# A change to a kernel

A Trainium2 kernel in raw Bass. Each change is traced through the code before it is run; then its result is given, and at the end why.

## The inputs

From the reference program:

~~~python
kernel_name = 'mk_decoder_postln_d2_seqx_r8_bf7d46'
~~~

The reference program's inputs, by name, type and shape:

~~~text
x: float32 [32, 128, 128]
ctx_1024: float32 [32, 128, 128]
fside_BxSx4_0: float32 [32, 128, 4]
L0_attn_Wq: float32 [128, 128]
L0_attn_bq: float32 [128]
L0_attn_Wk: float32 [32, 128]
L0_attn_bk: float32 [32]
L0_attn_Wv: float32 [32, 128]
L0_attn_bv: float32 [32]
L0_attn_Wo: float32 [128, 128]
L0_attn_bo: float32 [128]
L0_xattn_Wq: float32 [128, 1024]
L0_xattn_Wk: float32 [128, 1024]
L0_xattn_Wv: float32 [128, 1024]
L0_xattn_Wo: float32 [1024, 128]
L0_ffn_switch_w: float32 [128, 8]
L0_ffn_switch_b: float32 [8]
L0_ffn_w1: float32 [8, 128, 512]
L0_ffn_b1: float32 [8, 512]
L0_ffn_w2: float32 [8, 512, 128]
L0_ffn_b2: float32 [8, 128]
L1_attn_w_qkv: float32 [3072, 128]
L1_attn_w_out: float32 [128, 1024]
L1_attn_b_out: float32 [128]
L1_xattn_Wq: float32 [1024, 128]
L1_xattn_bq: float32 [1024]
L1_xattn_Wk: float32 [1024, 128]
L1_xattn_bk: float32 [1024]
L1_xattn_Wv: float32 [1024, 128]
L1_xattn_bv: float32 [1024]
L1_xattn_Wo: float32 [128, 1024]
L1_xattn_bo: float32 [128]
L1_xattn_Wg: float32 [16, 8]
L1_xattn_bg: float32 [16]
L1_ffn_router_w: float32 [128, 8]
L1_ffn_router_b: float32 [8]
L1_ffn_w1: float32 [8, 128, 512]
L1_ffn_b1: float32 [8, 512]
L1_ffn_w2: float32 [8, 512, 128]
L1_ffn_b2: float32 [8, 128]
~~~

## The kernel

This version passes the check below. Parts that the changes do not touch are left out, as marked.

~~~python
from contextlib import ExitStack
import numpy as np
import concourse.bass as bass
# ... lines 4 to 9 stand in the diff
NB = 32
S = 128
D = 128
H = 16
G = 4
HG = H // G
E = 8
F = 512
FC = F // 128
TB = 512
NT = NB * S // TB
TT = TB // S
EPS = 1e-5
CLIP = 1e-6
NEG = -1e30
TWO_PI_HI = 6.28125
TWO_PI_LO = 2 * np.pi - 6.28125
MAGIC = 1.5 * 2.0 ** 23
ANGLE_MAX = 3.1415925
class Core:
    def __init__(self, nc, stack, dram):
        self.nc = nc
        self.stack = stack
        self.dram = dram
        self.sems = []
        self.started = nc.alloc_semaphore("started")
        self.x_all = self.sb("x_all", [128, NB * D])
        self.xT_all = self.sb("xT_all", [128, NB * S])
        self.logits_all = self.sb("logits_all", [128, NB * E])
        self.ident = self.sb("ident", [128, 128])
        self.half_power = self.sb("half_power", [128, 4])
        self.eps_tile = self.sb("eps_tile", [128, 4])
        self.zeros = self.sb("zeros", [128, 1])
        self.half = self.sb("half", [128, 1])
        self.dve_mark = self.sb("dve_mark", [128, 1])
    def sb(self, name, shape, dt=F32, stack=None):
        return (stack or self.stack).enter_context(self.nc.sbuf_tensor(name, shape, dt))
    def ps(self, name, stack, shape=(128, 512), dt=F32):
        return stack.enter_context(self.nc.psum_tensor(name, list(shape), dt))
    def sem(self, name):
        handle = self.nc.alloc_semaphore(name)
        self.sems.append(handle)
        return handle
    def wait_apart(self, v, sem, value):
        v.wait_ge(sem, value)
        v.tensor_copy(self.dve_mark[:, :], self.eps_tile[:, 0:1])
    def end_phase(self):
        self.nc.clear_and_free_semaphores(self.sems)
        self.nc.all_engine_barrier()
        self.sems = []
def loads(n, b, par):
    return 8 * n * (b - par + 2)
def in_pairs(eng, batch, drain):
    batch(0, 0, 0, True)
    batch(1, 1, 1, True)
    with eng.Fori(0, NB // 2 - 2) as i:
        first = 2 * i + 2
        batch(first, 0, 2, True)
        batch(first + 1, 1, 2, True)
# ... lines 69 to 79 stand in the diff
    nc = core.nc
    s_consts = core.sem("consts_loaded")
    with nc.Block() as block:
        @block.sync
        def _(sp):
            sp.dma_start(core.ident[:, :], core.dram["identity"]).then_inc(s_consts, 16)
            sp.wait_ge(s_consts, 16)
        @block.gpsimd
        def _(pool):
            pool.memset(core.half_power[:, :], -0.5)
            pool.memset(core.zeros[:, :], 0.0)
            pool.memset(core.half[:, :], 0.5)
            pool.memset(core.eps_tile[:, :], EPS).then_inc(core.started, 1)
            pool.wait_ge(core.started, 1)
class Geometry:
    NJ = 8
    PB = NB // 2
    K = 64
    def __init__(self, core, st, emb):
        sb = lambda n, shape: core.sb("geo_" + n, shape, stack=st)
        NJ, PB = self.NJ, self.PB
        W = self.W = 2 * NJ * S
        self.dram, self.emb = core.dram, emb
        self.lo = sb("lo", [128, PB * S])
        self.hi = sb("hi", [128, PB * S])
        self.size = sb("size", [128, PB * S])
        self.lo_j = sb("lo_j", [128, PB * NJ])
        self.hi_j = sb("hi_j", [128, PB * NJ])
        self.size_j = sb("size_j", [128, PB * NJ])
        self.magic = sb("magic", [128, 2])
        self.quarter = sb("quarter", [128, 1])
        self.pos = sb("pos", [128, W])
        self.turns = sb("turns", [128, W])
        self.feat = sb("feat", [128, 2, W])
        self.s_in = core.sem("geo_boxes_loaded")
        self.s_pre = core.sem("geo_prepared")
        self.s_prelog = core.sem("geo_log_sizes")
        self.s_d = core.sem("geo_distance_step")
        self.s_dist = core.sem("geo_distance_ready")
        self.s_a = core.sem("geo_log_step")
        self.s_turns = core.sem("geo_turns_ready")
        self.s_r = core.sem("geo_reduce_step")
        self.s_angle = core.sem("geo_angle_ready")
        self.s_abs = core.sem("geo_abs_ready")
        self.s_feat = core.sem("geo_features_ready")
        self.s_out = core.sem("geo_stored")
    def load(self, sp):
        boxes = self.dram["boxesT"].rearrange("(i a) c n -> a c i n", a=2)
        for kind in range(2):
            for a in range(2):
                for co in range(2):
                    p = 64 * kind + 32 * a + 16 * co
                    for t, side in ((self.lo, 0), (self.hi, 1)):
                        sp.dma_start(t[p:p + 16, :].rearrange("p (b n) -> p b n", b=self.PB),
                                     broadcast_rows(boxes[a, 2 * side + co], 16)).then_inc(self.s_in, 16)
        sp.dma_start(self.lo_j[:, :], self.dram["boxes_lo_j"]).then_inc(self.s_in, 16)
        sp.dma_start(self.hi_j[:, :], self.dram["boxes_hi_j"]).then_inc(self.s_in, 16)
    def store(self, sp):
        with sp.Fori(0, NT) as q:
            sp.wait_ge(self.s_feat, q + 1)
            for c in range(2):
                for trig in range(2):
                    sp.dma_start(self.emb[bass.ds(2 * q + c, 1), trig, :, :].rearrange("a p n -> p (a n)"),
                                 self.feat[:, trig, c * self.NJ * S:(c + 1) * self.NJ * S])\
                        .then_inc(self.s_out, 16)
        sp.wait_ge(self.s_out, 64 * NT)
    def sizes(self, v):
        v.wait_ge(self.s_in, 16 * 18)
        v.memset(self.magic[:, 0:1], MAGIC)
        v.memset(self.magic[:, 1:2], -MAGIC)
        v.memset(self.quarter[:, :], float(np.pi / 2))
        v.tensor_tensor(self.size[:, :], self.hi[:, :], self.lo[:, :], ALU.subtract)
        v.tensor_tensor(self.size_j[:, :], self.hi_j[:, :], self.lo_j[:, :], ALU.subtract)\
            .then_inc(self.s_pre, 1)
        v.wait_ge(self.s_pre, 1)
        v.tensor_scalar(self.size[:, :], self.size[:, :], 1.0, None, ALU.add)
        v.tensor_scalar(self.size_j[:, :], self.size_j[:, :], 1.0, None, ALU.add).then_inc(self.s_pre, 1)
    def centres(self, v):
        K, lo, hi, lo_j, hi_j = self.K, self.lo, self.hi, self.lo_j, self.hi_j
        v.tensor_tensor(lo[0:K, :], lo[0:K, :], hi[0:K, :], ALU.add)
# ... lines 160 to 169 left out
    def grid(self, t, q, rows):
        return t[0:rows, bass.ts(q, 2 * S)].rearrange("p (c a n) -> p c a n", c=2, a=1)\
            .broadcast_to([rows, 2, self.NJ, S])
    def distance(self, v, q):
        NJ, K = self.NJ, self.K
        t = self.pos[:, :].rearrange("p (c n m) -> p c n m", c=2, n=NJ)
        if isinstance(q, int) and q == 0:
# ... lines 177 to 180 left out
        cols = self.lo_j[:, bass.ts(q, 2 * NJ)].rearrange("p (c n a) -> p c n a", c=2, a=1)\
            .broadcast_to([128, 2, NJ, S])
        v.tensor_tensor(t, self.grid(self.lo, q, 128), cols, ALU.subtract).then_inc(self.s_d, 1)
# ... lines 184 to 195 left out
    def turn(self, act, q):
        act.wait_ge(self.s_a, 3 * q + 1)
        act.activation(self.pos[:, :], self.pos[:, :], ACT.Copy, scale=100.0).then_inc(self.s_a, 1)
# ... lines 199 to 215 left out
    def sine(self, act, q):
        act.wait_ge(self.s_angle, q + 1)
        if not (isinstance(q, int) and q == 0):
# ... lines 219 to 226 left out
    def beside_act(self, act, i, e):
        first = isinstance(i, int) and i == 0
# ... lines 229 to 243 left out
    def beside_dve(self, v, i, e):
        first = isinstance(i, int) and i == 0
# ... lines 246 to 255 left out
    def last_act(self, act):
        self.whole(act, NT - 1)
        self.sine(act, NT - 1)
        self.absolute(act)
        self.cosine(act, NT - 1)
class Tail:
    def __init__(self, core, st, name, bias, router=None):
        self.core = core
# ... lines 264 to 303 left out
    def normalise(self, v, b, par):
        v.wait_ge(self.rstd_ready, b + 1)
        v.tensor_scalar(self.xn[:, par, :], self.res[:, :], self.mv[:, 0:1], self.rstd[:, 0:1],
                        ALU.subtract, ALU.mult).then_inc(self.xn_ready, 1)
    def keep(self, pool, b, par):
        pool.wait_ge(self.xn_ready, b + 1)
        pool.tensor_copy(self.core.x_all[:, bass.ts(b, D)], self.xn[:, par, :]).then_inc(self.xn_kept, 1)
# ... lines 311 to 315 left out
    def move_xT(self, act, b, bank):
        act.wait_ge(self.x_turned, b + 1)
        act.wait_ge(self.xT_kept, b + 1)
        act.activation(self.xs[:, :], bank[:, 0:S], ACT.Copy).then_inc(self.x_moved, 1)
    def keep_T(self, pool, b):
        pool.wait_ge(self.x_moved, b + 1)
        pool.tensor_copy(self.core.xT_all[:, bass.ts(b, S)], self.xs[:, :]).then_inc(self.xT_kept, 1)
    def route(self, pe, b, bank):
# ... lines 324 to 326 left out
        pe.matmul(bank[:, S:S + E], self.xs[:, :], self.router[0], start=True, stop=True)\
            .then_inc(self.logits_ready, 1)
    def move_logits(self, v, b):
# ... lines 330 to 332 left out
        v.tensor_tensor(self.core.logits_all[:, bass.ts(b, E)], self.bank[:, S:S + E], self.router[1],
# ... lines 334 to 338 left out
def attention_phase(core, name, kind, hd, scale, out_bias, router, weights, emb=None):
# ... lines 340 to 349 left out
    with st:
        sb = lambda n, shape, dt=F32: core.sb(f"{name}_{n}", shape, dt, stack=st)
        sem = lambda n: core.sem(f"{name}_{n}")
# ... lines 353 to 370 left out
        rw = sb("router_w", [128, E]) if router else None
        rb = sb("router_b", [128, E]) if router else None
# ... lines 373 to 412 left out
        s_w = sem("weights_loaded")
# ... lines 414 to 451 left out
        with nc.Block() as block:
            @block.sync
            def _(sp):
                for t, source in wl:
                    sp.dma_start(t, source).then_inc(s_w, 16)
                def load(half, par, wait):
# ... lines 458 to 460 left out
                    if rope:
                        sp.dma_start(src[:, par, :], dram["xT"][bass.ds(b, 1), :, :]
                                     .rearrange("a p n -> p (a n)")).then_inc(s_src[par], 16)
                    else:
                        sp.dma_start(src[:, par, :], dram["ctxT"][bass.ds(b, 1), :, :]
                                     .rearrange("a p n -> p (a n)")).then_inc(s_src[par], 16)
                    if boxes:
                        for trig in range(2):
                            for kind in range(2):
                                p, r = 64 * trig + 32 * kind, 64 * kind + 32 * par
                                sp.dma_start(feats[p:p + 32, par, :, :].rearrange("p a n -> p (a n)"),
                                             emb[bass.ds(half, 1), trig, r:r + 32, :]
# ... lines 473 to 478 left out
                with sp.Fori(1, NB // 2) as i:
# ... lines 480 to 482 left out
            def _(pe):
                def fill(k, b, n):
                    if isinstance(b, int) and FILLS[k] * b + n == 0:
                        return
                    pe.wait_ge(s_mov[k], FILLS[k] * b + n)
                def project(b, par, part):
# ... lines 489 to 510 left out
                    for k in range(2):
                        fill(k, b, part)
                        if part < 2:
                            w = wq if part == 0 else wk
                            xr = core.xT_all[:, bass.ts(b, S)] if part == 0 else src[:, par, :]
# ... lines 516 to 549 left out
                def turn_probs(b, g):
                    t = G * b + g
                    pe.wait_ge(s_gated if boxes else s_exp, t + 1)
                    if not (isinstance(t, int) and t == 0):
# ... lines 554 to 558 left out
                def weigh_values(b, par, g):
                    t = G * b + g
                    pe.wait_ge(s_pT, t + 1)
                    if rope:
                        if g == 0 and not (isinstance(b, int) and b == 0):
# ... lines 564 to 568 left out
                    if not (isinstance(t, int) and t == 0):
# ... lines 570 to 577 left out
                def turn_context(b, par, half, back):
                    pe.wait_ge(s_norm, G * b + 2 * half + 2)
                    cs = range(4 * half, 4 * half + 4)
# ... lines 581 to 584 left out
                    for c in cs:
# ... lines 586 to 590 left out
                def turn_back(b):
                    pe.wait_ge(s_raw, b + 1)
                    if not (isinstance(b, int) and b == 0):
# ... lines 594 to 671 left out
                pe.wait_ge(s_w, 16 * n_w)
# ... lines 673 to 684 left out
            def _(v):
                v.wait_ge(s_w, 16 * n_w)
# ... lines 687 to 693 left out
                if boxes:
# ... lines 695 to 701 left out
                    for part in range(3):
# ... lines 703 to 705 left out
                        if part < 2:
                            v.tensor_tensor(bg_rest[:, :], bg_rest[:, :], bg_part[:, part, :], ALU.subtract)\
# ... lines 708 to 767 left out
                def shift(b, g, first):
# ... lines 769 to 775 left out
                    v.tensor_tensor(shifted[:, g % 2, :, :], sc,
                                    top[:, g % 2, :].rearrange("p (h a) -> p h a", a=1)
                                    .broadcast_to([128, HG, S]), ALU.subtract).then_inc(s_shift, 1)
# ... lines 779 to 798 left out
                def residual(b, par):
                    if rope and isinstance(b, int) and b == 0:
                        v.wait_ge(s_x, 16)
                    tail.residual(v, b, bank_t[:, 0:D], core.x_all[:, bass.ts(b, D)])
# ... lines 803 to 846 left out
            def _(act):
                def empty(b, par, part):
                    if rope:
                        if part == 2:
                            act.wait_ge(s_prj[0], 2 * b + 2)
                            act.activation(kT[:, par, 0, :], bank_j[0][:, 0:S], ACT.Copy)\
# ... lines 853 to 857 left out
                    if part == 2:
                        act.activation(val[:, par, 0:8, 0:hd],
                                       bank_j[0][:, :].rearrange("p (h d) -> p h d", d=hd), ACT.Copy)\
# ... lines 861 to 863 left out
                    if not boxes:
                        act.activation(dst[:, par, 0:4, :].rearrange("p c n -> p (c n)"), bank_j[0][:, :],
                                       ACT.Copy).then_inc(s_mov[0], 1)
# ... lines 867 to 871 left out
                def move_probs(b, g):
                    act.wait_ge(s_turn, G * b + g + 1)
                    act.activation(probsT[:, :, :].rearrange("p h n -> p (h n)"), bank_p[:, :], ACT.Copy)\
                        .then_inc(s_pT, 1)
                def exponentials(b, g, first):
                    t = G * b + g
                    act.wait_ge(s_shift, t + 1)
                    if not first:
                        act.wait_ge(s_turn, t - 3)
                    act.activation(probs[:, g, :, :].rearrange("p h n -> p (h n)"),
                                   shifted[:, g % 2, :, :].rearrange("p h n -> p (h n)"), ACT.Exp,
                                   scale=scale).then_inc(s_exp, 1)
                def move_context(b, half):
                    act.wait_ge(s_cT, HALVES * b + half + 1)
                    n = CH // HALVES
                    bank = bank_g if rope else bank_t
                    act.activation(ctxT[:, n * half:n * half + n, :].rearrange("p c n -> p (c n)"),
                                   bank[:, 0:n * S], ACT.Copy).then_inc(s_cTm, 1)
                def move_raw(b):
                    act.wait_ge(s_ctx, G * b + G)
                    if not (isinstance(b, int) and b == 0):
                        act.wait_ge(s_back, b)
                    act.activation(raw[:, :, :].rearrange("p i n -> p (i n)"), bank_o[:, :], ACT.Copy)\
                        .then_inc(s_raw, 1)
                def batch(b, par, back, more, here=True):
                    for g in range(G):
                        if here:
                            exponentials(b, g, back == 0)
                        if g >= 2 and here:
                            move_probs(b, g - 2)
                        elif g < 2 and back:
                            move_probs(b - 1, g + 2)
                        if more:
                            empty(b + 1, 1 - par, g)
                        if g == 1 and back and not rope:
                            move_context(b - 1, 0)
                        if g == 2 and back == 2:
                            tail.move_xT(act, b - 2, bank_t)
                        if g == 3 and back:
                            move_context(b - 1, HALVES - 1)
                def drain():
                    batch(NB, 0, 2, False, False)
                    tail.move_xT(act, NB - 1, bank_t)
                def batch_rope(b, par, back, more, here=True):
                    for g in range(G):
                        if here:
                            exponentials(b, g, back == 0)
                        if g == 0 and back == 2:
                            move_context(b - 2, 0)
                        if g >= 2 and here:
                            move_probs(b, g - 2)
                        elif g < 2 and back:
                            move_probs(b - 1, g + 2)
                        if more:
                            empty(b + 1, 1 - par, g)
                        if g == 2 and back:
                            move_raw(b - 1)
                        if g == 3 and back == 2:
                            tail.move_xT(act, b - 2, bank_t)
                def drain_rope():
                    batch_rope(NB, 0, 2, False, False)
                    move_context(NB - 1, 0)
                    tail.move_xT(act, NB - 1, bank_t)
                for part in range(4):
                    empty(0, 0, part)
                in_pairs(act, *((batch_rope, drain_rope) if rope else (batch, drain)))
            @block.gpsimd
            def _(pool):
                pool_batches(pool, tail)
def pool_batches(pool, tail):
    tail.open_xT(pool)
    def batch(b, par):
        tail.rsqrt(pool, b)
        tail.keep(pool, b, par)
        tail.keep_T(pool, b)
    def pair(i):
        batch(2 * i, 0)
        batch(2 * i + 1, 1)
    first_apart(pool, NB // 2, pair)
def expert_phase(core, name, top2, out, emb=None):
    nc, dram = core.nc, core.dram
    st = ExitStack()
    with st:
# ... lines 955 to 961 stand in the diff
        order = sb("order", [128, E])
        hid = sb("hid", [128, 2, FC, TB])
        acc = sb("acc", [128, TT, D])
        gates = sb("gates", [128, NB, E])
        gcur = sb("gcur", [128, TT, E])
        gT = sb("gT", [E, TB])
        t_a = sb("t_a", [128, NB, E])
        t_b = sb("t_b", [128, NB, E])
        m_a = sb("m_a", [128, NB])
        m_b = sb("m_b", [128, NB])
        m_c = sb("m_c", [128, NB])
        t_c = sb("t_c", [128, NB, E])
        stats = sb("stats", [128, TT, 6])
        mv = sb("mv", [128, TT, 2])
        vpe = sb("vpe", [128, TT])
        rstd = sb("rstd", [128, TT])
        bank_h = [core.ps(f"{name}_ps_h{k}", st) for k in range(FC)]
# ... lines 979 to 985 stand in the diff
        s_gt = sem("gates_turned")
        s_gT = sem("gatesT_ready")
        s_b2 = sem("bias_ready")
        s_h = sem("hidden_ready")
        s_a = sem("activated")
        s_y = sem("y_ready")
        s_acc = sem("accumulated")
        s_ln = sem("norm_step")
        s_eps = sem("eps_added")
        s_rs = sem("rstd_ready")
        s_xn = sem("xn_ready")
        s_out = sem("stored")
        func = ACT.Relu if top2 else ACT.Gelu_apprx_tanh
        wp = "f1" if top2 else "f0"
        with nc.Block() as block:
            @block.sync
            def _(sp):
                sp.dma_start(b1[:, :, :].rearrange("p e c -> p (e c)"), dram[wp + "_b1"]).then_inc(s_w, 16)
                sp.dma_start(b2[:, :], dram[wp + "_b2"]).then_inc(s_w, 16)
                sp.dma_start(order[:, :], broadcast_rows(dram["order"], 128)).then_inc(s_w, 16)
                for e in range(E):
                    sp.dma_start(w1[:, e, :], dram[wp + "_w1"][e]).then_inc(s_w, 16)
                    sp.dma_start(w2[:, e, :, :], dram[wp + "_w2"][e].rearrange("(c p) n -> p c n", p=128))\
                        .then_inc(s_w, 16)
                if geo:
                    geo.load(sp)
                    geo.store(sp)
                if out is not None:
                    with sp.Fori(0, NT) as i:
                        sp.wait_ge(s_xn, i + 1)
                        sp.dma_start(out[bass.ts(i, TT), :, :].rearrange("b p n -> p b n"),
                                     core.x_all[:, bass.ts(i, TB)].rearrange("p (b n) -> p b n", b=TT))\
                            .then_inc(s_out, 16)
                    sp.wait_ge(s_out, 16 * NT)
            @block.tensor
# ... lines 1021 to 1027 stand in the diff
                            mm = pe.matmul(bank_y[e % 2][:, t * D:(t + 1) * D],
                                           hid[:, e % 2, c, t * S:(t + 1) * S], w2[:, e, c, :],
# ... lines 1030 to 1042 stand in the diff
                                mm = pe.transpose(bank_g[0:E, t * S:(t + 1) * S], gcur[:, t, :],
                                                  core.ident[:, :])
                            mm.then_inc(s_gt, 1)
                        else:
                            values(i, e - 1)
                        if e == 1:
                            pe.wait_ge(s_gT, i + 1)
                            for t in range(TT):
                                mm = pe.matmul(bank_b[:, t * D:(t + 1) * D], gT[:, t * S:(t + 1) * S],
                                               b2[:, :], start=True, stop=True)
                            mm.then_inc(s_b2, 1)
                    values(i, E - 1)
                first_apart(pe, NT, tokens)
            @block.scalar
            def _(act):
                if top2:
                    act.wait_ge(s_gs, 13)
                    act.activation(m_b[:, :], m_c[:, :], ACT.Exp).then_inc(s_gexp, 1)
                else:
# ... lines 1062 to 1076 stand in the diff
            def _(v):
                n = 0
                def did(ins):
                    nonlocal n
                    n += 1
# ... lines 1082 to 1087 stand in the diff
                rank = order[:, :].rearrange("p (a e) -> p a e", a=1).broadcast_to([128, NB, E])
                def first_of_largest(src_, top, pick, tmp, mt):
                    did(v.tensor_reduce(top[:, :], src_, AX.X, ALU.max))
                    did(v.tensor_tensor(pick[:, :, :], src_, wide(top), ALU.is_equal))
                    did(v.tensor_tensor(tmp[:, :, :], pick[:, :, :], rank, ALU.mult))
                    did(v.tensor_reduce(mt[:, :], tmp[:, :, :], AX.X, ALU.max))
                    did(v.tensor_tensor(pick[:, :, :], tmp[:, :, :], wide(mt), ALU.is_equal))
                first_of_largest(lg, m_a, gates, t_a, m_b)
                if not top2:
                    did(v.tensor_tensor(t_a[:, :, :], lg, wide(m_a), ALU.subtract))
                    v.wait_ge(s_gexp, 1)
                    did(v.tensor_reduce(m_b[:, :], t_b[:, :, :], AX.X, ALU.add))
                    did(v.reciprocal(m_b[:, :], m_b[:, :]))
                    did(v.tensor_tensor(gates[:, :, :], gates[:, :, :], wide(m_b), ALU.mult))
                else:
                    did(v.tensor_scalar(t_a[:, :, :], gates[:, :, :], NEG, None, ALU.mult))
                    did(v.tensor_tensor(t_b[:, :, :], t_a[:, :, :], lg, ALU.add))
                    first_of_largest(t_b[:, :, :], m_c, t_c, t_a, m_b)
                    did(v.tensor_tensor(m_c[:, :], m_c[:, :], m_a[:, :], ALU.subtract))
                    v.wait_ge(s_gexp, 1)
                    did(v.tensor_scalar(m_a[:, :], m_b[:, :], 1.0, None, ALU.add))
                    did(v.reciprocal(m_a[:, :], m_a[:, :]))
                    did(v.tensor_tensor(m_b[:, :], m_b[:, :], m_a[:, :], ALU.mult))
                    did(v.tensor_tensor(gates[:, :, :], gates[:, :, :], wide(m_a), ALU.mult))
# ... lines 1112 to 1118 stand in the diff
                        .then_inc(s_gcur, 1)
                    v.wait_ge(s_gt, i + 1)
                    v.tensor_copy(gT[:, :], bank_g[0:E, :]).then_inc(s_gT, 1)
                    v.wait_ge(s_b2, i + 1)
                    v.tensor_tensor(acc[:, :, :].rearrange("p t d -> p (t d)"), bank_b[:, :],
                                    core.x_all[:, bass.ts(i, TB)], ALU.add).then_inc(s_ln, 1)
                    v.wait_ge(s_ln, 3 * i + 1)
                    for e in range(E):
                        v.wait_ge(s_y, E * i + e + 1)
                        if e > 0:
                            v.wait_ge(s_acc, E * i + e)
                        for t in range(TT):
                            ins = v.scalar_tensor_tensor(
# ... lines 1132 to 1137 stand in the diff
                    for t in range(TT):
                        ins = v.bn_stats(stats[:, t, :], acc[:, t, :])
                    ins.then_inc(s_ln, 1)
                    core.wait_apart(v, s_ln, 3 * i + 2)
                    for t in range(TT):
                        ins = v.bn_aggr(mv[:, t, :], stats[:, t, :])
                    ins.then_inc(s_ln, 1)
                    v.wait_ge(s_rs, i + 1)
                    for t in range(TT):
# ... lines 1147 to 1153 stand in the diff
            def _(pool):
                with pool.Fori(0, NT) as i:
                    pool.wait_ge(s_ln, 3 * i + 3)
                    pool.tensor_tensor(vpe[:, :], mv[:, :, 1], core.eps_tile[:, :], ALU.add).then_inc(s_eps, 1)
                    pool.wait_ge(s_eps, i + 1)
                    pool.tensor_tensor(rstd[:, :], vpe[:, :], core.half_power[:, :], ALU.pow).then_inc(s_rs, 1)
def block_attention_phase(core):
    nc, dram = core.nc, core.dram
    name, HD, CH = "l1a", 64, 8
    QX, KX = 64, 96
    QW, KW = QX + S, S + KX
    VW = HD + 4
    FILLS = 10
    TAIL_STEPS = 4
    st = ExitStack()
    with st:
        sb = lambda n, shape, dt=F32: core.sb(f"{name}_{n}", shape, dt, stack=st)
        sem = lambda n: core.sem(f"{name}_{n}")
        bank_s = [core.ps(f"{name}_ps_scores{k}", st) for k in range(2)]
        bank_j = [core.ps(f"{name}_ps_project{k}", st) for k in range(2)]
        bank_o = [core.ps(f"{name}_ps_context{k}", st) for k in range(2)]
        bank_t = core.ps(f"{name}_ps_tail", st)
        bank_x = core.ps(f"{name}_ps_x", st)
        wq = sb("wq", [128, H * HD])
        wk = sb("wk", [128, H * HD])
        wv = sb("wv", [128, H * HD])
        wo = sb("wo", [128, CH, D])
        bias = sb("bias", [128, D])
        mask = sb("mask", [128, 2, 32])
        quad = sb("quad", [128, 4])
        level_w = sb("level_w", [128, 4])
        xs = sb("xs", [128, D])
        xe = sb("xe", [128, 2, QX + S + KX])
        pairs = sb("pairs", [128, 64])
        quads = sb("quads", [128, 32])
        qT = sb("qT", [128, 2, CH, QW])
        kT = sb("kT", [128, 2, CH, KW])
        val = sb("val", [128, 2, H, VW])
        shifted = sb("shifted", [128, 2, 16, 32])
        top = sb("top", [128, 2, 16])
        probs = sb("probs", [128, 2, 16, 32])
        fine = sb("fine", [128, 2, 8, 32])
        fineT = sb("fineT", [128, 2, 8, 32])
        probsT = sb("probsT", [128, 2, 8, S])
        sums = sb("sums", [128, HG, 4])
        inv = sb("inv", [128, HG])
        ctx = sb("ctx", [128, 2, H, HD])
        ctxT = sb("ctxT", [128, CH, S])
        tail = Tail(core, st, name, bias[:, :])
        tail.bank = bank_x
        s_w = sem("weights_loaded")
        s_set = sem("constants_set")
        s_xs = sem("x_copied")
        s_in = sem("x_in_turned")
        s_xe = sem("x_in_moved")
        s_pool = sem("pool_step")
        s_prj = [sem("projected0"), sem("projected1")]
        s_mov = [sem("moved0"), sem("moved1")]
        s_scores = sem("scores_ready")
        s_sh = sem("shift_step")
        s_shift = sem("shifted")
        s_exp = sem("exp_ready")
        s_fine = sem("expanded")
        s_fineT = sem("expanded_turned")
        s_placed = sem("far_placed")
        s_near = sem("near_placed")
        s_ctx = sem("context_ready")
        s_sum = sem("sum_step")
        s_norm = sem("context_scaled")
        s_cT = sem("context_turned")
        s_cTm = sem("contextT_ready")
        wl = [(wq[:, :], dram["a1_wq"]), (wk[:, :], dram["a1_wk"]), (wv[:, :], dram["a1_wv"]),
              (wo[:, :, :], dram["a1_wo"].rearrange("(c p) n -> p c n", p=128)),
              (bias[:, :], broadcast_rows(dram["a1_bo"], 128)),
              (mask[:, :, :].rearrange("p a n -> p (a n)"), dram["level_mask"]),
              (quad[:, :], dram["quadrant"]), (level_w[:, :], dram["level_weight"])]
        def heads(g):
            return [8 * (g // 2) + 2 * i + g % 2 for i in range(HG)]
        def empty_bank(copy, par, f):
            bank = bank_j[f % 2]
# ... lines 1234 to 1239 left out
        with nc.Block() as block:
            @block.sync
            def _(sp):
                for t, source in wl:
                    sp.dma_start(t, source).then_inc(s_w, 16)
            @block.tensor
            def _(pe):
# ... lines 1247 to 1265 left out
                def project(b, par, *fills):
                    if 0 in fills:
                        pe.wait_ge(s_pool, 4 * (b + 1))
                    for f in fills:
                        k = f % 2
                        if not (isinstance(b, int) and b == 0 and f < 2):
# ... lines 1272 to 1282 left out
                def weigh_values(b, par, g):
# ... lines 1284 to 1286 left out
                    if not (isinstance(b, int) and b == 0 and g < 2):
# ... lines 1288 to 1309 left out
                def batch(b, par, back, more):
                    ahead = not (isinstance(b, int) and b >= NB - 2)
# ... lines 1312 to 1348 left out
                pe.wait_ge(s_w, 16 * len(wl))
# ... lines 1350 to 1356 left out
            def _(act):
                def move_in(b, par):
                    act.wait_ge(s_in, b + 1)
                    act.activation(xe[:, par, QX:QX + S], bank_x[:, 0:S], ACT.Copy).then_inc(s_xe, 1)
# ... lines 1361 to 1365 left out
                def empty(b, par, fills):
                    for f in fills:
                        act.wait_ge(s_prj[f % 2], 5 * b + f // 2 + 1)
                        empty_bank(lambda o, i: act.activation(o, i, ACT.Copy), par, f)\
                            .then_inc(s_mov[f % 2], 1)
                def move_context(b, half):
                    act.wait_ge(s_cT, 2 * b + half + 1)
                    act.activation(ctxT[:, 4 * half:4 * half + 4, :].rearrange("p c n -> p (c n)"),
                                   bank_t[:, :], ACT.Copy).then_inc(s_cTm, 1)
                def batch(b, par, back, more):
# ... lines 1376 to 1378 left out
                    if not (isinstance(b, int) and b >= NB - 2):
# ... lines 1380 to 1403 left out
            def _(v):
                def shift(b, X):
# ... lines 1406 to 1414 left out
                    v.tensor_tensor(shifted[:, X, :, :], shifted[:, X, :, :],
                                    top[:, X, :].rearrange("p (h a) -> p h a", a=1)
                                    .broadcast_to([128, 16, 32]), ALU.subtract).then_inc(s_shift, 1)
# ... lines 1418 to 1453 left out
                def batch(b, par, back, more):
# ... lines 1455 to 1460 left out
                    if back:
                        tail.residual(v, b - 1, bank_t[:, 0:D], core.x_all[:, bass.ts(b - 1, D)])
                    for g in range(G):
                        scale_context(b, par, g)
                def drain():
                    b = NB - 1
                    tail.normalise(v, b - 1, 0)
                    tail.residual(v, b, bank_t[:, 0:D], core.x_all[:, bass.ts(b, D)])
                    tail.normalise(v, b, 1)
                v.wait_ge(s_w, 16 * len(wl))
# ... lines 1471 to 1480 left out
            def _(pool):
                def copy_in(b):
                    pool.tensor_copy(xs[:, :], core.x_all[:, bass.ts(b, D)]).then_inc(s_xs, 1)
# ... lines 1484 to 1509 left out
                def batch(b, par, back, more):
                    if not (isinstance(b, int) and b >= NB - 2):
# ... lines 1512 to 1536 left out
        core = Core(nc, stack, dram)
# ... lines 1538 to 1550 left out
def constants():
# ... lines 1552 to 1558 left out
    c["order"] = np.arange(E, 0, -1).astype(f)
# ... lines 1560 to 1569 left out
def host_arrays(x, ctx_1024, fside_BxSx4_0, **w):
# ... lines 1571 to 1600 left out
    for p, n in (("f0", "L0_ffn_"), ("f1", "L1_ffn_")):
        r = "switch_" if p == "f0" else "router_"
        c[p + "_router_w"], c[p + "_router_b"] = a[n + r + "w"], a[n + r + "b"]
        c[p + "_w1"], c[p + "_w2"], c[p + "_b2"] = a[n + "w1"], a[n + "w2"], a[n + "b2"]
        c[p + "_b1"] = a[n + "b1"].reshape(E, FC, 128).transpose(2, 0, 1).reshape(128, E * FC)
# ... lines 1606 to 1619 left out
~~~

## The check

Each version is built for the chip and then run in the instruction-level simulator with its race detector on. The run must end, and the outputs must be finite and agree with the reference within bounds. A version can fail by a data race, a semaphore race, a deadlock, NaN or inf, wrong values, a read of memory that it has not written, or a refusal by the build. The simulator fills memory that was never written with NaN and refuses most reads of bytes that still belong to an earlier tile. The race detector takes semaphore waits and drains, with what follows from them, as order. Queue order serves between TensorE's matmuls and transposes, except in the row-tile case below; on another engine it does not order a compute instruction's write after an earlier compute instruction's read, whatever the distance. It also counts as data races, when nothing orders them, two engines on one PSUM bank and 32-partition quadrant, reads included; two matmuls from different row tiles of one tiling mode into one bank and quadrant; and two Pool instructions in which different Q7 cores both read or both write the same 16 partitions, the cores being counted from each operand's start partition. A wait on an engine's compute instruction covers its earlier compute instructions. Most reads of SBUF or PSUM bytes last written under another tensor's name are refused, padding included.

## Change 1, to the kernel above

~~~diff
--- before.py
+++ after.py
@@ -4,6 +4,7 @@
 from concourse import mybir
 F32 = mybir.dt.float32
 BF16 = mybir.dt.bfloat16
+F32R = mybir.dt.float32r
 ALU = mybir.AluOpType
 ACT = mybir.ActivationFunctionType
 AX = mybir.AxisListType
@@ -69,11 +70,15 @@
     batch(NB - 2, 0, 2, True)
     batch(NB - 1, 1, 2, False)
     drain()
-def first_apart(eng, n, step, apart=1):
+def first_apart(eng, n, step, apart=1, last=0):
     for i in range(apart):
         step(i)
-    with eng.Fori(apart, n) as i:
+    with eng.Fori(apart, n - last) as i:
         step(i)
+    for i in range(n - last, n):
+        step(i)
+def is_first(i):
+    return isinstance(i, int) and i == 0
 def broadcast_rows(ap, n):
     return bass.AP(tensor=ap.tensor, offset=ap.offset, ap=[[0, n]] + [list(p) for p in ap.ap])
 def setup_phase(core):
@@ -955,7 +960,10 @@
         geo = Geometry(core, st, emb) if emb is not None else None
         sb = lambda n, shape, dt=F32: core.sb(f"{name}_{n}", shape, dt, stack=st)
         sem = lambda n: core.sem(f"{name}_{n}")
-        w1 = sb("w1", [128, E, F])
+        w1h = sb("w1_high", [128, E, F], F32R)
+        w1l = sb("w1_low", [128, E, F], F32R)
+        xh = sb("x_high", [128, TB], F32R)
+        xl = sb("x_low", [128, TB], F32R)
         w2 = sb("w2", [128, E, FC, D])
         b1 = sb("b1", [128, E, FC])
         b2 = sb("b2", [E, D])
@@ -979,7 +987,12 @@
         bank_y = [core.ps(f"{name}_ps_y{k}", st) for k in range(2)]
         bank_g = core.ps(f"{name}_ps_gT", st)
         bank_b = core.ps(f"{name}_ps_bias", st)
+        w1 = hid[:, :, :, :].rearrange("p a c n -> p (a c n)").rearrange("p (e f) -> p e f", e=E)
         s_w = sem("weights_loaded")
+        s_w1h = sem("w1_high_ready")
+        s_w1l = sem("w1_low_ready")
+        s_xh = sem("x_high_ready")
+        s_xl = sem("x_low_ready")
         s_gs = sem("gate_step")
         s_gexp = sem("gate_exp")
         s_gcur = sem("gates_copied")
@@ -1021,7 +1034,7 @@
             def _(pe):
                 def values(i, e):
                     pe.wait_ge(s_a, FC * E * i + FC * (e + 1))
-                    if e >= 2 or not isinstance(i, int):
+                    if e >= 2 or not is_first(i):
                         pe.wait_ge(s_acc, E * i + e - 1)
                     for t in range(TT):
                         for c in range(FC):
@@ -1030,13 +1043,18 @@
                                            start=(c == 0), stop=(c == FC - 1))
                     mm.then_inc(s_y, 1)
                 pe.wait_ge(s_w, 16 * (3 + 2 * E))
+                pe.wait_ge(s_w1l, E)
                 def tokens(i):
+                    pe.wait_ge(s_xl, i + 1)
                     for e in range(E):
                         for c in range(FC):
-                            if e > 0 or not isinstance(i, int):
+                            if e > 0 or not is_first(i):
                                 pe.wait_ge(s_a, FC * E * i + FC * (e - 1) + c + 1)
-                            pe.matmul(bank_h[c][:, :], w1[:, e, c * 128:(c + 1) * 128],
-                                      core.xT_all[:, bass.ts(i, TB)], start=True, stop=True).then_inc(s_h, 1)
+                            cs = slice(c * 128, (c + 1) * 128)
+                            pe.matmul(bank_h[c][:, :], w1h[:, e, cs], xh[:, :], start=True, stop=False)
+                            pe.matmul(bank_h[c][:, :], w1l[:, e, cs], xh[:, :], start=False, stop=False)
+                            pe.matmul(bank_h[c][:, :], w1h[:, e, cs], xl[:, :], start=False, stop=True)\
+                                .then_inc(s_h, 1)
                         if e == 0:
                             pe.wait_ge(s_gcur, i + 1)
                             for t in range(TT):
@@ -1062,15 +1080,23 @@
                     act.wait_ge(s_gs, 6)
                     act.activation(t_b[:, :, :], t_a[:, :, :], ACT.Exp).then_inc(s_gexp, 1)
                 act.wait_ge(s_w, 16 * (3 + 2 * E))
+                def high(i):
+                    act.activation(xh[:, :], core.xT_all[:, bass.ts(i, TB)], ACT.Copy).then_inc(s_xh, 1)
+                for e in range(E):
+                    act.activation(w1h[:, e, :], w1[:, e, :], ACT.Copy).then_inc(s_w1h, 1)
+                high(0)
+                act.wait_ge(s_w1l, E)
                 def tokens(i):
                     for e in range(E):
                         for c in range(FC):
                             act.wait_ge(s_h, FC * (E * i + e) + c + 1)
                             act.activation(hid[:, e % 2, c, :], bank_h[c][:, :], func,
                                            bias=b1[:, e, c:c + 1]).then_inc(s_a, 1)
+                        if e == E - 1 and not (isinstance(i, int) and i == NT - 1):
+                            high(i + 1)
                         if geo:
                             geo.beside_act(act, i, e)
-                first_apart(act, NT, tokens, 2 if geo else 1)
+                first_apart(act, NT, tokens, 2 if geo else 1, 1)
                 if geo:
                     geo.last_act(act)
             @block.vector
@@ -1082,6 +1108,15 @@
                     ins.then_inc(s_gs, 1)
                     v.wait_ge(s_gs, n)
                 v.wait_ge(s_w, 16 * (3 + 2 * E))
+                def low(i):
+                    v.wait_ge(s_xh, i + 1)
+                    v.tensor_tensor(xl[:, :], core.xT_all[:, bass.ts(i, TB)], xh[:, :].bitcast(F32),
+                                    ALU.subtract).then_inc(s_xl, 1)
+                for e in range(E):
+                    v.wait_ge(s_w1h, e + 1)
+                    v.tensor_tensor(w1l[:, e, :], w1[:, e, :], w1h[:, e, :].bitcast(F32), ALU.subtract)\
+                        .then_inc(s_w1l, 1)
+                low(0)
                 lg = core.logits_all[:, :].rearrange("p (b e) -> p b e", e=E)
                 def wide(t):
                     return t[:, :].rearrange("p (b a) -> p b a", a=1).broadcast_to([128, NB, E])
@@ -1112,7 +1147,7 @@
                     did(v.tensor_tensor(t_c[:, :, :], t_c[:, :, :], wide(m_b), ALU.mult))
                     did(v.tensor_tensor(gates[:, :, :], gates[:, :, :], t_c[:, :, :], ALU.add))
                 def tokens(i):
-                    if not isinstance(i, int):
+                    if not is_first(i):
                         v.wait_ge(s_gt, i)
                     v.tensor_copy(gcur[:, :, :].rearrange("p t e -> p (t e)"),
                                   gates[:, :, :].rearrange("p b e -> p (b e)")[:, bass.ts(i, TT * E)])\
@@ -1132,6 +1167,8 @@
                                 out=acc[:, t, :], in0=bank_y[e % 2][:, t * D:(t + 1) * D],
                                 scalar=gcur[:, t, e:e + 1], in1=acc[:, t, :], op0=ALU.mult, op1=ALU.add)
                         ins.then_inc(s_acc, 1)
+                        if e == E - 2 and not (isinstance(i, int) and i == NT - 1):
+                            low(i + 1)
                         if geo:
                             geo.beside_dve(v, i, e)
                     v.wait_ge(s_acc, E * i + E)
@@ -1147,7 +1184,7 @@
                         ins = v.tensor_scalar(core.x_all[:, bass.ds(i * TB + t * D, D)], acc[:, t, :],
                                               mv[:, t, 0:1], rstd[:, t:t + 1], ALU.subtract, ALU.mult)
                     ins.then_inc(s_xn, 1)
-                first_apart(v, NT, tokens)
+                first_apart(v, NT, tokens, 1, 1)
                 if geo:
                     geo.reduce(v, NT - 1)
             @block.gpsimd
~~~

### Trace

1. The diff, hunk by hunk.
 - Imports: the alias `F32R`.
 - Helpers: `first_apart` gains `last`, peeling trailing trips as Python ints; `is_first(i)` is new.
 - `expert_phase` SBUF: `w1` [128, 8, 512] fp32 goes; `w1h`, `w1l` [128, 8, 512] and `xh`, `xl` [128, 512] arrive, all F32R.
 - `w1` becomes a view of `hid`; semaphores `s_w1h`, `s_w1l`, `s_xh`, `s_xl` are added.
 - TensorE: waits on `s_w1l` and `s_xl`; three matmuls per chunk into `bank_h[c]`; `is_first` tests.
 - ScalarE: `high(i)`, a loop of eight copies into `w1h`, a wait on `s_w1l`, `high(i + 1)` at e = 7, one peeled last trip.
 - VectorE: `low(i)`, a loop of eight subtractions into `w1l`, `low(0)` ahead of the gates, `low(i + 1)` at e = 6, an `is_first` test, a peeled last trip.

2. Shapes and space. `hid` holds 2·4·512 = 4096 elements per partition and `w1` needs 8·512 = 4096, so the view fits exactly. The net addition is 16 + 16 + 2 + 2 − 16 = 20 KiB per partition. With geometry (about 57.5 KiB), the core tensors (about 33.6 KiB) and the expert tensors (about 77.5 KiB) the sum is about 169 KiB, well below the roughly 208 KiB usable. PSUM stays at 4 + 2 + 1 + 1 = 8 banks.

3. Do the weights in `hid` get overwritten before they are split? The DMA writes them under `hid`'s own name, and both splitters wait `s_w >= 16 * (3 + 2 * E)` = 304. ScalarE's first write of `hid[:, e % 2, c, :]` stands behind `act.wait_ge(s_w1l, E)`, which VectorE reaches only after its eighth read of `w1`. That wait closes the hazard.

4. Operand legality. ScalarE and VectorE write SBUF tensors of a 4-byte dtype, and TensorE reads `w1h`, `w1l`, `xh`, `xl` from SBUF in one dtype per matmul, with 128 stationary columns and 512 moving columns. Each output is one 2 KiB bank. The group is `start=True`, then two with `start=False`, nothing else opening in that bank between them, so the accumulation rule of the Trainium skill's PSUM page holds. The skill does not give float32r's rounding; high plus low restores the value to the extent that the copy rounds. `.bitcast(F32)` keeps the tensor and the element size.

5. Reuse of `xh` and `xl` in the steady state. At i = 3, e = 7, ScalarE has waited `s_h` up to 4·(24 + 7) + 4 = 128, the last third matmul of token block 3. That covers every TensorE read of both tensors. VectorE's `low(3)` read of `xh` precedes those matmuls through `s_xl >= 4`. So `high(4)` writes safely. `low(4)` waits `s_xh >= 5`, hence also follows the matmuls. TensorE's block 4 waits `s_xl >= 5`. Last trip: `high(7)` and `low(7)` run in block 6, counts reach 8, and block 7 skips them because i is the int 7.

6. Can `low(i + 1)` at e = 6 hold the ring up? It needs expert 7's activations, which need TensorE's hidden matmuls for e = 7. Those are issued before `values(i, 6)`, whose result VectorE has already consumed by then. The matmul path closes. For the geometry instance, `beside_act` and `beside_dve` are left out, so whether `beside_act(i, 6)` waits on `beside_dve(i, 6)` cannot be settled.

7. Peeling. TensorE calls `first_apart(pe, NT, tokens)`, so only i = 0 is an int there. VectorE now gets the int 7; `if not is_first(i): v.wait_ge(s_gt, i)` then still waits for 7. The bank waits at e = 0, i = 1 are `s_a >= 32 - 4 + c + 1`, the earlier block's last activation of chunk c. These close.

8. Startup order on ScalarE, followed instruction by instruction. The stream begins with the old gate part: in the top-1 form, `act.wait_ge(s_gs, 6)` and then the `ACT.Exp` into `t_b`; in the top-2 form, `act.wait_ge(s_gs, 13)` and the `Exp` into `m_b`. Only afterwards come `act.wait_ge(s_w, ...)`, the loop `act.activation(w1h[:, e, :], w1[:, e, :], ACT.Copy).then_inc(s_w1h, 1)` and `high(0)`. So `s_w1h` stays 0 until `s_gs` reaches 6 or 13.

9. Startup order on VectorE. After `v.wait_ge(s_w, ...)` the first trip of the new loop is `v.wait_ge(s_w1h, e + 1)` with e = 0, so it needs `s_w1h >= 1`. The loop and `low(0)` stand before `lg = ...` and `first_of_largest(lg, ...)`. The increments of `s_gs` are inside `did`, `ins.then_inc(s_gs, 1)`, and `did` is first called in `first_of_largest`, after the loop. Defining `did` earlier emits nothing.

10. Does anything else raise either semaphore? `s_w1h` has only ScalarE's loop and `s_gs` only `did`. Sync issues DMAs counted on `s_w`; TensorE waits on `s_w1l >= 8`, and the Pool engine waits on `s_ln >= 3`. None helps. Could ScalarE pass its head wait and run the later copies? The Trainium skill's TensorE page calls the ScalarE and VectorE queues strict FIFO, and the wait stands at the head of the program, so no. ScalarE stays at `s_gs` = 0 against 6, VectorE at `s_w1h` = 0 against 1: a two-engine cycle. In the earlier kernel VectorE ran the gates right after `s_w`, so `s_gs` reached 6 without ScalarE; the new loop closes the cycle.

11. Weighing. The cycle is met in the first `expert_phase`, before any of its expert matmuls, on every schedule and in both the top-1 and top-2 forms. The geometry question in step 6 is only possible and later. Buffer reuse, space and accumulation hold on the printed lines; a builder objection to a float32r operand is the remaining alternative. The forecast is that the run stops with ScalarE and VectorE waiting on each other.

Verdict before the run: it deadlocks (chance of passing: 3 in 100).

### Result

The version deadlocked.

~~~text
DeadlockException: Deadlock detected!
simulate(): machine quiescent with 28 timeline(s) still parked — deadlock:
  core 0 I-10955: parked on SemWait { wait: SyncWait { sync_type: semaphore, id: 111, ant_name: Some("geo_features_ready"), wait_mode: sem_ge_reg, wait_value: None, wait_reg: Some("SP_tmp_3162") }, receive_overhead_ns: 0 }
  core 0 I-3196: parked on SemWait { wait: SyncWait { sync_type: semaphore, id: 115, ant_name: Some("l0f_w1_low_ready"), wait_mode: sem_ge_imm, wait_value: Some(8), wait_reg: None }, receive_overhead_ns: 12 }
  core 0 I-3850: parked on SemWait { wait: SyncWait { sync_type: semaphore, id: 118, ant_name: Some("l0f_gate_step"), wait_mode: sem_ge_imm, wait_value: Some(6), wait_reg: None }, receive_overhead_ns: 8 }
  core 0 I-4308: parked on SemWait { wait: SyncWait { sync_type: semaphore, id: 114, ant_name: Some("l0f_w1_high_ready"), wait_mode: sem_ge_imm, wait_value: Some(1), wait_reg: None }, receive_overhead_ns: 7 }
[cut]
~~~

## Trying a fix

Steps 8 to 10 found this fault. `l0f_gate_step` at 6 (I-3850) is ScalarE's head wait, `l0f_w1_high_ready` at 1 (I-4308) VectorE's first loop trip; `l0f_w1_low_ready` at 8 (I-3196) follows. The message is cut. Moving ScalarE's gate block behind its split breaks the cycle.

~~~diff
--- before.py
+++ after.py
@@ -1074,10 +1074,4 @@
             @block.scalar
             def _(act):
-                if top2:
-                    act.wait_ge(s_gs, 13)
-                    act.activation(m_b[:, :], m_c[:, :], ACT.Exp).then_inc(s_gexp, 1)
-                else:
-                    act.wait_ge(s_gs, 6)
-                    act.activation(t_b[:, :, :], t_a[:, :, :], ACT.Exp).then_inc(s_gexp, 1)
                 act.wait_ge(s_w, 16 * (3 + 2 * E))
                 def high(i):
@@ -1087,4 +1081,10 @@
                 high(0)
                 act.wait_ge(s_w1l, E)
+                if top2:
+                    act.wait_ge(s_gs, 13)
+                    act.activation(m_b[:, :], m_c[:, :], ACT.Exp).then_inc(s_gexp, 1)
+                else:
+                    act.wait_ge(s_gs, 6)
+                    act.activation(t_b[:, :, :], t_a[:, :, :], ACT.Exp).then_inc(s_gexp, 1)
                 def tokens(i):
                     for e in range(E):
~~~

Both engines now split first and gate second: ScalarE's copies need only `s_w`, VectorE's eight subtractions and `low(0)` need only those copies, and then `s_gs` can rise to 6 or 13. Counts, space and the guard on `hid` stay as they were. The remaining risks are the left-out geometry waits around `low(i + 1)` at e = 6 and the numerical precision of float32r. Neither has been reached by a run, so a pass is likely but not certain. Chance of passing: 77 in 100.

The patched version passed the check.

The run confirms that the order now closes and that the split values meet the bounds; it was not run on a chip. The patch cures the fault and adds no needless order, since VectorE's gates follow its `w1l` loop anyway. ScalarE's gate part gives up its place ahead of `s_w`. Moving VectorE's split behind its gates is another place, untested.

## Why change 1 failed

The cycle is read from the code: each engine reaches its waits in stream order, so two waits deadlock when each one's increment stands behind the other. The gate wait also heads ScalarE in the passing kernel; there VectorE ran the gates right after `s_w`, which protected it.

A chip would hang too (not run): the Trainium skill's page on hangs names an unsatisfiable set of semaphore waits as a usual cause.

The trace in hindsight. The forecast was right. Steps 8 to 10 decided it; the zeros of both semaphores come from the code. The recounts agree: 5 + 1 = 6 gate steps in the top-1 form and 5 + 2 + 5 + 1 = 13 in the top-2 form, the latter not run to its wait in the failing version.

Step 6 left open whether `beside_act` at e = 6 waits on VectorE, resting on left-out lines; the patched version keeps `low(i + 1)` there and passes, so in the simulator it does not block. Step 11's doubt about a float32r operand is settled for the build, since the program reached simulation, and for the values by the patched version.

To carry over. When a change makes one engine wait on another's new startup work, list both instruction streams from the top and check that the producer has no earlier wait on something that the consumer does only after its new wait.
